# A change to a kernel

A Trainium2 kernel in raw Bass. Each change is traced through the code before it is run; then its result is given, and at the end why.

## The inputs

From the reference program:

~~~python
kernel_name = 'mk_adaln_d2_jaxref_r8_8c1278'
~~~

The reference program's inputs, by name, type and shape:

~~~text
L0_attn_x: float32 [8, 256, 128]
L0_attn_W_dkv: float32 [128, 32]
L0_attn_W_uk: float32 [32, 512]
L0_attn_W_uv: float32 [32, 512]
L0_attn_W_dq: float32 [128, 64]
L0_attn_W_uq: float32 [64, 512]
L0_attn_W_qr: float32 [64, 256]
L0_attn_W_kr: float32 [128, 32]
L0_attn_W_out: float32 [512, 128]
L0_attn_idx_wq: float32 [128, 256]
L0_attn_idx_wk: float32 [128, 64]
L0_attn_idx_w: float32 [4]
L0_attn_raw_delta: float32 [16]
L0_ffn_wqkv: float32 [2, 128, 1536]
L0_ffn_q_scale: float32 [2, 64]
L0_ffn_k_scale: float32 [2, 64]
L0_ffn_wo: float32 [2, 512, 128]
L0_ffn_ln_g: float32 [2, 128]
L0_ffn_ln_b: float32 [2, 128]
L0_ffn_w1: float32 [2, 128, 682]
L0_ffn_b1: float32 [2, 682]
L0_ffn_w2: float32 [2, 341, 128]
L0_ffn_b2: float32 [2, 128]
L0_c: float32 [8, 128]
L0_wmod: float32 [128, 768]
L1_attn_W_qkv: float32 [384, 128]
L1_attn_b_qkv: float32 [384]
L1_attn_W_out: float32 [128, 128]
L1_attn_b_out: float32 [128]
L1_ffn_gate_w: float32 [16, 128]
L1_ffn_expert_bias: float32 [16]
L1_ffn_w_gate: float32 [16, 128, 128]
L1_ffn_w_up: float32 [16, 128, 128]
L1_ffn_w_down: float32 [16, 128, 128]
L1_ffn_shared_gate_w: float32 [128, 128]
L1_ffn_shared_up_w: float32 [128, 128]
L1_ffn_shared_down_w: float32 [128, 128]
L1_c: float32 [8, 128]
L1_wmod: float32 [128, 768]
~~~

## The kernel

This version passes the check below. Parts that the changes do not touch are left out, as marked.

~~~python
import math
from contextlib import ExitStack
import numpy as np
import concourse.bass as bass
from concourse import mybir
F32 = mybir.dt.float32
BF16 = mybir.dt.bfloat16
U32 = mybir.dt.uint32
ALU = mybir.AluOpType
ACT = mybir.ActivationFunctionType
AX = mybir.AxisListType
P = 128
B, L, D = 8, 256, 128
NB = 2
PASSES = B // NB
NT = NB * L // P
W = NB * L
H, DH, DR, DC, DQ = 8, 64, 32, 32, 64
IH = 4
LW, RANKS = 64, 32
GT = L - LW
GP = 4
NG = GT // GP
GF = DC + 2 * DR
WIN = 64
HID = 341
SETUP = ("weights_loaded", "late_loaded", "cols_set", "setup_exp", "c_act_ready", "delta_ready", "delta_sin", "mod_mm", "absorb_mm",
         "setup_done", "dve_setup_step", "act_setup_step")
ACROSS = ("x_loaded", "y_stored")
HC = [128, 128, 85]
E1, TOPK = 16, 8
H1, D1 = 16, 8
WMAX = 192
EXCLUDED, FORWARD, TAKEN = -3.0e38, -1.0e30, -3.4e38
MASKED = -1.0e30
SCALE_A = float(DH + DR) ** -0.5
SCALE_1 = 1.0 / math.sqrt(D1)
ROUTE = 2.826
PACKED = {"ident": (P,), "mask_a": (P + WMAX,), "mask_w": (P + WMAX,), "mask_i": (LW + RANKS + WMAX,),
# ... lines 40 to 42 left out
PACKED_LOADS = 2
LN_AND_EXP = "natural_log_exp_and_others"
LN_SHIFT = 65536.0
def shape_constants():
# ... lines 47 to 55 left out
    rank = np.arange(LW, LW + RANKS).astype(f)[None, :] * np.tile(theta, 2)[:, None]
# ... lines 57 to 86 left out
    c["pick"] = np.tile(np.eye(E1, dtype=f), (3, 1))
# ... lines 88 to 90 left out
    def __init__(self, eng, sem):
        self.eng, self.sem, self.n = eng, sem, 0
    def mark(self, ins):
        ins.then_inc(self.sem, 1)
        self.n += 1
        return self.n
    def wait(self, n=None):
        self.eng.wait_ge(self.sem, self.n if n is None else n)
    def link(self, ins):
        self.mark(ins)
        self.wait()
def program(nc, A, out, idx_scratch, score_scratch):
    ctx = ExitStack()
    with ctx:
        def sb(name, shape, dt=F32):
            return ctx.enter_context(nc.sbuf_tensor(name, shape, dt))
        done = ctx.enter_context(nc.semaphore("pass_done"))
        go = {n: ctx.enter_context(nc.semaphore("go_" + n)) for n in ("sp", "act", "dve", "pe")}
        sems = {}
        def sig(name):
            if name not in sems:
                sems[name] = ctx.enter_context(nc.semaphore(name))
            return sems[name]
# ... lines 114 to 116 left out
        def weight(name, shape, to=loads):
            t = sb("w_" + name, shape)
            to.append((t[tuple(slice(None) for _ in shape)], A[name]))
            return t
# ... lines 121 to 125 left out
        def packed(name):
            first = sum(width[n] for n in list(PACKED)[:list(PACKED).index(name)])
            view = all_packed[:, first:first + width[name]]
            axes = "abc"[:len(PACKED[name])]
            return view.rearrange(f"p ({' '.join(axes)}) -> p {' '.join(axes)}", **dict(zip(axes, PACKED[name])))
        ident = packed("ident")
# ... lines 132 to 161 left out
        w1v = packed("w1v")
        b1v = packed("b1v")
        w1o = packed("w1o")
# ... lines 165 to 188 left out
        b1out = sb("b1out", [P, 1])
# ... lines 190 to 207 left out
        xT = sb("xT", [P, W])
        fT = sb("fT", [P, W])
        hT = sb("hT", [P, W])
        sh = sb("sh", [P, NB, L])
        mod = sb("mod", [P, 12, NB])
# ... lines 213 to 221 left out
        xc, sq, rstd = big[:, 0:W], big[:, W:2 * W], big[:, 2 * W:3 * W]
# ... lines 223 to 239 left out
        k1T, q1T = kto[:, 0:W], kto[:, W:2 * W]
        q_own = kto[:, 2 * W:6 * W].rearrange("p (s h n) -> p s h n", s=4, h=4)
# ... lines 242 to 252 left out
        v_own = wide[:, 0:NT * H1 * 32].rearrange("p (k g j n) -> p k g j n", k=NT, g=4, j=4)
        moe_g = wide[:, 2048:3072].rearrange("p (s n) -> p s n", s=2)
        moe_h = wide[:, 3072:4096].rearrange("p (s n) -> p s n", s=2)
        PT = sb("PT", [P, 4, 512])
# ... lines 257 to 265 left out
        rsm = sb("rsm", [P, 4 * NT + 8 * NT])
        combT = sb("combT", [E1, W])
        ps = ctx.enter_context(nc.psum_tensor("ps", [P, 8, 512], F32))
        def pass_end(eng, name):
            eng.drain().then_inc(done, 1)
            eng.wait_ge(go[name], 1)
            eng.sem_clear(go[name])
        def cols(k):
            return slice(P * k, P * k + P)
        def bcols(b):
            return slice(L * b, L * b + L)
        def keys(T):
            return P if T == 0 else WMAX
        def key_cols(b, T):
            return slice(L * b, L * b + P) if T == 0 else slice(L * b + LW, L * b + L)
        def SA(a, T, width):
            if a < 4 and a >= 2:
                first = GT * H + (a - 2) * H * (P + RANKS)
                flat = wide[:, first:first + H * width]
            else:
                flat = SAf[:, 2048 * T:2048 * T + H * width]
            return flat.rearrange("p (h n) -> p h n", h=H)
        def bc(ap, axis, n):
            v = ap.unsqueeze(axis)
            shape = list(v.shape)
            shape[axis] = n
            return v.broadcast_to(shape)
# ... lines 293 to 295 left out
        comb_rem = big[:, 1856:1920]
        y_tok = PT[:, 3, :].rearrange("p (k n) -> p k n", k=NT)
        combS = PT[0:3 * E1, 0, 0:W // 2].bitcast(BF16)
        ls1, rl1 = (t[:, 0:8, :].rearrange("p u h -> p (u h)") for t in (ls, rl))
        def probs1(u):
            return SAf[:, 1024 * (u % 4):1024 * (u % 4) + 1024].rearrange("p (e n) -> p e n", e=4)
        def turned_copy1(eng, u, which, done_):
            z = 2 * u + which
            eng.wait_ge(sig("l1_turned"), z + 1)
            if u >= 2:
                eng.wait_ge(sig("l1_pv"), u - 1)
            if which == 0:
                ins = eng.activation(PT[:, z % 4, :], ps[:, 4 + z % 3, :], ACT.Copy)
            else:
                ins = eng.tensor_copy(PT[:, z % 4, :], ps[:, 4 + z % 3, :])
            ins.then_inc(sig(done_), 1)
        def turn_bank(a, u):
            return (4, 5, 4, 5)[u] if a < 4 else (4, 5, 6, 5)[u]
        UNITS = {0: [(0, 0), (4, 0)], 1: [(0, 0), (0, 1), (4, 0), (4, 1)]}
        UNITS_BEFORE = [0, 2, 6, 8]
        block = ctx.enter_context(nc.Block())
        @block.sync
        def _(sp):
            for dst, src in loads:
                sp.dma_start(dst, src).then_inc(sig("weights_loaded"), 16)
            for dst, src in rows:
                n = dst.shape[-1] if len(dst.shape) == 2 else dst.shape[1] * dst.shape[2]
                flat = dst[:, :] if len(dst.shape) == 2 else dst[:, :, :].rearrange("p a n -> p (a n)")
                sp.dma_start(flat, src.to_broadcast([P, n])).then_inc(sig("weights_loaded"), 16)
            src = A["x"][0:NB, :, :].rearrange("b (t p) d -> p (b t) d", p=P)
            sp.dma_start(x_tok[:, :, :], src).then_inc(sig("x_loaded"), 16)
            for dst, src in late_loads:
                sp.dma_start(dst, src).then_inc(sig("late_loaded"), 16)
            sp.sem_inc(sig("y_stored"), 16)
            with sp.Fori(0, PASSES) as it:
                sp.wait_ge(sig("x_turned"), 1)
                src = A["x"][bass.ds(NB * it + NB, NB), :, :].rearrange("b (t p) d -> p (b t) d", p=P)
                sp.dma_start(x_tok[:, :, :], src).then_inc(sig("x_loaded"), 16)
                for b in range(NB):
                    sp.wait_ge(sig("top_ready"), 2 * b + 2)
# ... lines 336 to 343 left out
                def save_scores(b):
                    for n in range(3):
                        sp.wait_ge(sig("gsc_ready"), 3 * b + n + 1)
                        to = score_scratch[b, n, :].rearrange("(m q c) -> q m c", q=4, c=512)
                        sp.dma_start(to, gsc[:, n, :]).then_inc(sig("gsc_saved"), 16)
                def scores_back(b, T):
                    sp.wait_ge(sig("gsc_saved"), 48 * (b + 1))
                    sp.wait_ge(sig("hot_ready"), 2 * NB)
                    if b > 0:
                        sp.wait_ge(sig("gathT_mm"), 3 * NB)
                    for n in ([0] if T == 0 else [1, 2]):
                        p0 = LW if n == 0 else LW * (n - 1)
                        for t in range(GP):
                            own = score_scratch[b, n, :].rearrange("(t h g u r) -> t u g h r", t=GP, h=H, g=16, u=GP)
                            sp.dma_start(SA(2 * b + T, T, keys(T) + RANKS)[p0 + t:p0 + LW:GP, :, keys(T):], own[t, t])\
                              .then_inc(sig(f"gsc_back_{b}_{T}"), 16)
                def probs_out(b, T):
                    sp.wait_ge(sig("att_prob"), 2 * (2 * b + T + 1))
                    if b > 0:
                        sp.wait_ge(sig("xg_turned"), b)
                    for n in ([0] if T == 0 else [1, 2]):
                        p0 = LW if n == 0 else LW * (n - 1)
                        for t in range(GP):
                            sp.dma_start(xg[:, n, RANKS * t:RANKS * t + RANKS],
                                         SA(2 * b + T, T, keys(T) + RANKS)[p0 + t:p0 + LW:GP, :, keys(T):])\
                              .then_inc(sig(f"xg_loaded{T}"), 16)
# ... lines 370 to 388 left out
        def _(dve):
# ... lines 390 to 447 left out
            with dve.Fori(0, PASSES) as it:
                st = Steps(dve, sig("dve_step"))
                st.link(dve.tensor_copy(mod[:, :, :], modT[:, :, bass.ds(NB * it, NB)]))
                def layernorm(n, src, modulate):
                    for b in range(NB):
                        dve.wait_ge(sig("ln_mean"), 2 * n + b + 1)
                        dve.tensor_tensor(xc[:, bcols(b)], src[:, bcols(b)], ps[:, b, 0:L], ALU.subtract)\
                           .then_inc(sig("ln_centered"), 1)
                    dve.wait_ge(sig("ln_centered"), 2 * n + 2)
                    for b in range(NB):
                        dve.wait_ge(sig("ln_rstd"), 2 * n + b + 1)
                        st.link(dve.tensor_tensor(xc[:, bcols(b)], xc[:, bcols(b)], rstd[:, bcols(b)], ALU.mult))
                        modulate(b).then_inc(sig("ln_out"), 1)
                def by_batch(c, s, dst):
                    return lambda b: dve.tensor_scalar(dst[:, bcols(b)], xc[:, bcols(b)], mod[:, c, b:b + 1],
                                                       mod[:, s, b:b + 1], ALU.mult, ALU.add)
# ... lines 464 to 483 left out
                def tile_norm(a, T, width):
                    for half in range(2):
                        hs = slice(4 * half, 4 * half + 4)
                        dve.wait_ge(sig("att_exp"), 2 * a + half + 1)
                        st.link(dve.reciprocal(rl[:, a % 4, hs], ls[:, a % 4, hs]))
                        v = SA(a, T, width)[:, hs, :]
                        dve.tensor_tensor(v, v, bc(rl[:, a % 4, hs], 2, width), ALU.mult).then_inc(sig("att_prob"), 1)
                def tile_pt(a, T):
                    for u in range(len(UNITS[T])):
                        if u % 2:
                            dve.wait_ge(sig("pt_mm"), 12 * (a // 4) + UNITS_BEFORE[a % 4] + u + 1)
                            rows_ = P if UNITS[T][u][1] == 0 else LW
                            dve.tensor_copy(PT[0:rows_, u, :], ps[0:rows_, turn_bank(a, u), :]).then_inc(sig("pt_dve"), 1)
# ... lines 497 to 567 left out
                for b in range(NB):
# ... lines 569 to 572 left out
                    dve.scalar_tensor_tensor(xl, ps[:, 6, L:L + GT], mod[:, 2, b:b + 1], xl, ALU.mult, ALU.add)\
                       .then_inc(sig("x_updated"), 1)
                def shift(n, b):
                    f = fT[:, bcols(b)]
                    dve.tensor_copy(sh[0:64, b, :], f[0:64]).then_inc(sig("shifted"), 1)
                    dve.tensor_copy(sh[64:P, b, 1:L], f[64:P, 0:L - 1]).then_inc(sig("shifted"), 1)
                    dve.wait_ge(sig("shifted"), 4 * n + 2 * b + 2)
                dve.wait_ge(sig("x_updated"), 2)
                layernorm(1, xT[:, :], by_batch(4, 3, fT))
                for b in range(NB):
                    dve.wait_ge(sig("ln_out"), 2 + b + 1)
                    shift(0, b)
                for l in range(2):
# ... lines 586 to 604 left out
                    def normed_keys(k):
                        m = NT * l + k
                        dve.wait_ge(sig("rs_ready"), m + 1)
                        nt = nb[:, 14:16, :].rearrange("p u h -> p (u h)")
                        st.link(dve.tensor_tensor(nt, ssq[:, k, :], rs[:, k, :], ALU.mult))
                        st.link(dve.scalar_tensor_tensor(nt, nt, -0.5, rs[:, k, :], ALU.mult, ALU.mult))
                        st.link(dve.scalar_tensor_tensor(rs[:, k, :], nt, 1.5, rs[:, k, :], ALU.add, ALU.mult))
                        st.mark(dve.tensor_scalar(cqs[:, k, :], rs[:, k, 0:H], 8.0, None, ALU.mult))
                        kk = qk_own[k][:, 512:1024].rearrange("p (h n) -> p h n", h=H)
                        dve.wait_ge(sig("qk_added"), m + 1)
                        dve.tensor_tensor(kk, kk, bc(rs[:, k, H:], 2, DH), ALU.mult).then_inc(sig("qk_ready"), 1)
# ... lines 616 to 636 left out
                    def affine(b):
                        return dve.tensor_scalar(hT[:, bcols(b)], xc[:, bcols(b)], ln_gb[:, l, 0:1], ln_gb[:, l, 1:2],
                                                 ALU.mult, ALU.add)
# ... lines 640 to 646 left out
                    for b in range(NB):
                        dve.wait_ge(sig("f_down"), NB * l + b + 1)
                        f = fT[:, bcols(b)]
                        dve.scalar_tensor_tensor(f, ps[:, 6 + b, 0:L], b2[:, l:l + 1], f, ALU.add, ALU.add)\
                           .then_inc(sig("f_done"), 1)
                        dve.wait_ge(sig("f_done"), NB * l + b + 1)
                        if l == 0:
                            shift(2, b)
                        else:
                            dve.scalar_tensor_tensor(xT[:, bcols(b)], f, mod[:, 5, b:b + 1], xT[:, bcols(b)],
                                                     ALU.mult, ALU.add).then_inc(sig("x_updated"), 1)
                dve.wait_ge(sig("x_updated"), 4)
                layernorm(4, xT[:, :], by_batch(7, 6, hT))
                dve.wait_ge(sig("qk1_mm"), 2)
                dve.tensor_scalar(k1T, ps[:, 1, :], b1k[:, 0:1], None, ALU.add).then_inc(sig("k1_copied"), 1)
                for u in range(4 * NT):
                    dve.wait_ge(sig("l1_mm"), u + 1)
                    b0 = 2 * (u % 2)
                    st.link(dve.tensor_reduce(mx[:, u, 0:4].rearrange("p (g j) -> p g j", j=2),
                                              ps[:, b0:b0 + 2, :].rearrange("p g (j n) -> p g j n", j=2), AX.X, ALU.max))
                    dve.tensor_scalar(nb[:, u, 0:4], mx[:, u, 0:4], -SCALE_1, None, ALU.mult).then_inc(sig("l1_bias"), 1)
                    if u > 0:
                        turned_copy1(dve, u - 1, 1, "l1_pt_dve")
                turned_copy1(dve, u, 1, "l1_pt_dve")
                dve.wait_ge(sig("l1_exp"), 4 * NT)
                dve.reciprocal(rl1, ls1).then_inc(sig("l1_recip"), 1)
                dve.wait_ge(sig("l1_recip_wide"), 1)
                dve.wait_ge(sig("l1_pv"), 4 * NT)
                dve.tensor_tensor(hT[:, :], ps[:, 7, :], xc, ALU.mult).then_inc(sig("att1_ready"), 1)
                dve.wait_ge(sig("l1_out"), 1)
                for b in range(NB):
                    st.link(dve.tensor_scalar(xc[:, bcols(b)], ps[:, 1, bcols(b)], b1out[:, 0:1], mod[:, 8, b:b + 1],
                                              ALU.add, ALU.mult))
                    dve.tensor_tensor(xT[:, bcols(b)], xT[:, bcols(b)], xc[:, bcols(b)], ALU.add).then_inc(sig("x_updated"), 1)
                dve.wait_ge(sig("x_updated"), 6)
                layernorm(5, xT[:, :], by_batch(10, 9, hT))
                v4 = lambda ap: ap.rearrange("p (k e) -> p k e", e=E1)
                den, sc, sel, rep, msk, wgt = (rt[:, i, :] for i in range(6))
                dve.wait_ge(sig("route_exp"), 1)
                st.link(dve.tensor_scalar(den, den, 1.0, None, ALU.add))
                st.link(dve.reciprocal(sc, den))
                st.link(dve.tensor_tensor(v4(sel), v4(sc), bc(e_bias[:, :], 1, NT), ALU.add))
                for k in range(NT):
                    st.mark(dve.max(rsm[:, 8 * k:8 * k + 8], v4(sel)[:, k, :]))
                st.wait()
                for k in range(NT):
                    st.mark(dve.match_replace(v4(rep)[:, k, :], rsm[:, 8 * k:8 * k + 8], v4(sel)[:, k, :], TAKEN))
                st.wait()
                st.link(dve.tensor_tensor(msk, rep, sel, ALU.not_equal))
                st.link(dve.tensor_tensor(wgt, msk, sc, ALU.mult))
# ... lines 697 to 699 left out
                for s in range(3):
                    st.link(dve.tensor_copy(comb_part, comb_rem))
                    ins = dve.tensor_copy(comb3[:, :, s, :], v4(comb_part))
                    if s < 2:
                        st.mark(ins)
                        st.link(dve.tensor_tensor(comb_rem, comb_rem, comb_part, ALU.subtract))
                ins.then_inc(sig("comb_ready"), 1)
                for e in range(E1 + 1):
                    s = e % 2
# ... lines 709 to 713 left out
                    if e > 0:
                        st.link(ins)
                        dve.wait_ge(sig("e_comb"), e)
                        ins = dve.tensor_tensor(moe_h[:, s, :], moe_h[:, s, :], ps[:, 4 + s, :], ALU.mult)
                    ins.then_inc(sig("e_hidden"), 1)
                dve.wait_ge(sig("e_down"), E1 + 1)
                for b in range(NB):
                    dve.scalar_tensor_tensor(xT[:, bcols(b)], ps[:, 6, bcols(b)], mod[:, 11, b:b + 1], xT[:, bcols(b)],
                                             ALU.mult, ALU.add).then_inc(sig("x_updated"), 1)
                pass_end(dve, "dve")
        @block.scalar
        def _(act):
# ... lines 726 to 736 left out
            with act.Fori(0, PASSES) as it:
                st = Steps(act, sig("act_step"))
                act.preload_act_table_set(LN_AND_EXP)
                act.wait_ge(sig("x_turned"), 1)
                act.activation(xT[:, :], ps[:, 0, :], ACT.Copy).then_inc(sig("xT_copied"), 1)
                def layernorm(n):
                    for b in range(NB):
                        act.wait_ge(sig("ln_centered"), 2 * n + b + 1)
                        act.activation(sq[:, bcols(b)], xc[:, bcols(b)], ACT.Square).then_inc(sig("ln_squared"), 1)
                    for b in range(NB):
                        r = rstd[:, bcols(b)]
                        act.wait_ge(sig("ln_var"), 2 * n + b + 1)
                        st.link(act.activation(r, ps[:, 2 + b, 0:L], ACT.Ln, bias=eps_col[:, :]))
                        act.activation(r, r, ACT.Exp, scale=-0.5).then_inc(sig("ln_rstd"), 1)
                def tile_exp(a, T, width, scale):
                    for h in range(H):
                        if h % 4 == 0:
                            act.wait_ge(sig("att_bias"), 2 * a + h // 4 + 1)
                        v = SA(a, T, width)[:, h, :]
                        ins = act.activation(v, v, ACT.Exp, bias=nb[:, a % 4, h:h + 1],
                                             scale=SCALE_A if scale is None else scale[:, h:h + 1],
                                             accum_out=ls[:, a % 4, h:h + 1])
                        if h % 4 == 3:
                            ins.then_inc(sig("att_exp"), 1)
                def tile_pt(a, T):
                    for u in range(0, len(UNITS[T]), 2):
                        act.wait_ge(sig("pt_mm"), 12 * (a // 4) + UNITS_BEFORE[a % 4] + u + 1)
                        act.activation(PT[:, u, :], ps[:, turn_bank(a, u), :], ACT.Copy)\
                           .then_inc(sig("pt_act"), 1)
                def tile_out(a, dst):
                    act.wait_ge(sig("att_pv"), a + 1)
                    n = dst.shape[1]
                    act.activation(dst[:, :, cols(a % 4)], ps[:, 7, 0:n * P].rearrange("p (i n) -> p i n", i=n), ACT.Copy)\
                       .then_inc(sig("o_copied"), 1)
                layernorm(0)
                for i, (dst, bank) in enumerate(((kiT, 3), (qiT[:, 0, :], 4), (qiT[:, 1, :], 5))):
                    act.wait_ge(sig("a_proj"), i + 1)
                    act.activation(dst, ps[:, bank, :], ACT.Copy).then_inc(sig("a_copied"), 1)
                act.wait_ge(sig("a_proj"), 4)
                act.activation(cqT[:, :], ps[0:DQ, 2, :], ACT.Copy).then_inc(sig("a_copied"), 1)
                act.wait_ge(sig("kv_proj"), 1)
                kvp = ps[:, 6, 0:NT * (DC + DR)].rearrange("p (k n) -> p k n", k=NT)
# ... lines 779 to 790 left out
                def split_copy(i, src, n):
                    if n > 0:
                        act.wait_ge(sig("kv_split"), n)
                    act.activation(kv_part[i][:, :, :], src, ACT.Copy).then_inc(sig("kv_split"), 1)
# ... lines 795 to 799 left out
                def query_parts(k):
# ... lines 801 to 811 left out
                    act.activation(qa[k % 2][:, :, 0:DC], lat, ACT.Copy).then_inc(sig("q_latent"), 1)
                    act.activation(qb[k % 2][:, :, 0:DC], lat, ACT.Copy).then_inc(sig("q_latent"), 1)
                query_parts(0)
                split_copy(1, kv_rem[:, 0, :, :], 2)
                for k in range(NT):
# ... lines 817 to 827 left out
                    for i in range(2):
                        src = ps[0:GF, 3 + i, :].rearrange("p (h t) -> p t h", h=4)[:, p0:P, :]
                        act.activation(qbT[:, k // 2, t0:t1, 4 * i:4 * i + 4], src, ACT.Copy).then_inc(sig("qb_copied"), 1)
                for b in range(NB):
                    if b > 0:
                        act.wait_ge(sig("gsc_saved"), 48 * b)
                    for n in range(3):
# ... lines 835 to 838 left out
                        act.wait_ge(sig("gscore_mm"), 3 * b + n + 1)
                        act.activation(gsc[:, n, :], ps[:, (4, 2, 3)[n], :], ACT.Copy).then_inc(sig("gsc_ready"), 1)
                def gathered(b):
                    act.wait_ge(sig("xg_turned"), b + 1)
                    act.wait_ge(sig("pdiag_zero"), 1)
                    for t in range(GP):
                        part = slice(RANKS * t, RANKS * t + RANKS)
                        act.activation(pdiag[part, :, t, :], ps[part, 2, 0:3 * P].rearrange("p (j h) -> p j h", h=H),
                                       ACT.Copy).then_inc(sig("pdiag_ready"), 1)
                    if b > 0:
                        act.wait_ge(sig("a_out"), 2 * b)
# ... lines 850 to 854 left out
                for a in range(2 * NB + 2):
                    T = a % 2
# ... lines 857 to 865 left out
                for l in range(2):
                    def values(b, c):
                        act.wait_ge(sig("v_mm"), 6 * l + 3 * b + c + 1)
                        r = LW if c == 2 else P
                        act.activation(vt[0:r, b, c, :], ps[0:r, 4 + c % 2, :], ACT.Copy).then_inc(sig("v_copied"), 1)
                    def squares(k):
                        m = NT * l + k
                        act.wait_ge(sig("qk_mm"), m + 1)
                        if k >= 2:
                            act.wait_ge(sig("ssq_ready"), m - 1)
                        act.activation(SAf[:, 1024 * (k % 2):1024 * (k % 2) + 1024]
                                       .rearrange("p (s n) -> p s n", s=2),
                                       ps[:, 2 * (k % 2):2 * (k % 2) + 2, :], ACT.Square).then_inc(sig("qk_squared"), 1)
                    squares(0)
                    squares(1)
                    for k in range(NT):
# ... lines 882 to 894 left out
                        qt = ps[:, 6, :].rearrange("p (i n) -> p i n", i=4)
                        act.activation(q_half[0:DH, :, 0, cols(k)], qt[0:DH], ACT.Copy).then_inc(sig("q_copied"), 1)
                        act.activation(q_half[DH:P, :, 1, cols(k)], qt[DH:P], ACT.Copy).then_inc(sig("q_copied"), 1)
                        act.activation(kT[:, :, cols(k)], ps[:, 7, :].rearrange("p (i n) -> p i n", i=4), ACT.Copy)\
                           .then_inc(sig("k_copied"), 1)
# ... lines 900 to 910 left out
                    for c in range(3):
                        m = HC[c]
                        act.wait_ge(sig("f_g"), 3 * l + c + 1)
                        act.activation(PT[0:m, c, :], ps[0:m, 3 + c, :], ACT.Gelu, bias=b1[0:m, l, 1, c:c + 1])\
                           .then_inc(sig("f_gelu"), 1)
                    act.preload_act_table_set(LN_AND_EXP)
                layernorm(4)
                act.wait_ge(sig("qk1_mm"), 1)
                act.activation(q1T, ps[:, 0, :], ACT.Identity, bias=b1q[:, :]).then_inc(sig("q1_copied"), 1)
                act.wait_ge(sig("v1_mm"), 1)
                act.wait_ge(sig("v_zero"), 1)
                for j in range(4):
                    src = ps[:, 2, :].rearrange("p (k g j n) -> p k g j n", k=NT, g=4, j=4)
                    for k in range(NT):
                        act.activation(v_own[:, k, :, j, D1 * j:D1 * j + D1], src[:, k, :, j, :], ACT.Copy)\
                           .then_inc(sig("v1_copied"), 1)
                for u in range(4 * NT):
                    act.wait_ge(sig("l1_bias"), u + 1)
                    if u >= 4:
                        act.wait_ge(sig("l1_turned"), 2 * u - 6)
                    for e in range(4):
                        ins = act.activation(probs1(u)[:, e, :], ps[:, 2 * (u % 2) + e // 2, L * (e % 2):L * (e % 2) + L],
                                             ACT.Exp, bias=nb[:, u, e:e + 1], scale=SCALE_1,
                                             accum_out=ls1[:, H1 * (u // 4) + 4 * e + u % 4:H1 * (u // 4) + 4 * e + u % 4 + 1])
                    ins.then_inc(sig("l1_exp"), 1)
                    if u > 0:
                        turned_copy1(act, u - 1, 0, "l1_pt_act")
                turned_copy1(act, u, 0, "l1_pt_act")
                act.wait_ge(sig("l1_recip_turned"), 1)
                act.activation(combT[:, :], ps[0:H1, 0, :], ACT.Copy).then_inc(sig("l1_recip_copied"), 1)
                act.wait_ge(sig("l1_recip_mm"), 1)
                act.activation(xc, ps[:, 1, :], ACT.Copy).then_inc(sig("l1_recip_wide"), 1)
                layernorm(5)
                act.wait_ge(sig("route_mm"), 1)
                act.activation(rt[:, 0, :], ps[:, 7, 0:NT * E1], ACT.Exp, scale=-1.0).then_inc(sig("route_exp"), 1)
                for e in range(E1 + 1):
                    if e == 2:
                        act.wait_ge(sig("comb_turned"), 1)
                        act.activation(combS, ps[0:3 * E1, 7, :], ACT.Copy).then_inc(sig("comb_copied"), 1)
                    act.wait_ge(sig("e_gate"), e + 1)
                    if e >= 2:
                        act.wait_ge(sig("e_hidden"), e - 1)
                    act.activation(moe_g[:, e % 2, :], ps[:, e % 2, :], ACT.Silu).then_inc(sig("e_silu"), 1)
                act.wait_ge(sig("y_turned"), 1)
                act.activation(y_tok[:, :, :], ps[:, 7, :].rearrange("p (k n) -> p k n", k=NT), ACT.Copy).then_inc(sig("y_ready"), 1)
                pass_end(act, "act")
        @block.tensor
        def _(pe):
# ... lines 959 to 971 left out
            last.then_inc(sig("absorb_mm"), 1)
            mm(ps[:, 5, 0:1], w1o[:, :], b1v[:, :], start=True, stop=True).then_inc(sig("absorb_mm"), 1)
            pe.wait_ge(sig("c_act_ready"), 1)
            for j in range(12):
# ... lines 976 to 979 left out
            with pe.Fori(0, PASSES) as it:
# ... lines 981 to 984 left out
                last.then_inc(sig("x_turned"), 1)
                def layernorm(n, src, source=None, before=0, each=1):
                    for b in range(NB):
                        if source is not None:
                            pe.wait_ge(sig(source), before + each * (b + 1))
                        mm(ps[:, b, 0:L], mean_mat[:, :], src[:, bcols(b)], start=True, stop=True).then_inc(sig("ln_mean"), 1)
                    for b in range(NB):
                        pe.wait_ge(sig("ln_squared"), 2 * n + b + 1)
                        mm(ps[:, 2 + b, 0:L], mean_mat[:, :], sq[:, bcols(b)], start=True, stop=True).then_inc(sig("ln_var"), 1)
                    pe.wait_ge(sig("ln_out"), 2 * n + 2)
                def tile_scores(a, T, queries_of, keys_of):
                    k, n = a % 4, keys(T)
                    for h in range(H):
                        if a > 0 and h % 2 == 0:
                            pe.wait_ge(sig("att_evac"), 4 * a - 3 + h // 2)
                        last = mm(ps[:, h // 2, n * (h % 2):n * (h % 2) + n], queries_of(h, cols(k)),
                                  keys_of(h, key_cols(k // 2, T)), start=True, stop=True)
                        if h % 2:
                            last.then_inc(sig("att_mm"), 1)
                def tile_pt(a, T, width):
                    for u, (h0, c) in enumerate(UNITS[T]):
                        first, n = (0, P) if c == 0 else (P, LW)
                        pe.wait_ge(sig("att_prob"), 2 * a + h0 // 4 + 1)
                        if u == 2 and a < 4:
                            pe.wait_ge(sig("pt_act"), pt_act(a) + 1)
                        if u == 3:
                            pe.wait_ge(sig("pt_dve"), pt_act(a) + 1)
                        for i in range(4):
                            last = pe.transpose(ps[0:n, turn_bank(a, u), P * i:P * i + P],
                                                SA(a, T, width)[:, h0 + i, first:first + n], ident[:, :])
                        last.then_inc(sig("pt_mm"), 1)
                def pt_act(a):
                    return 6 * (a // 4) + UNITS_BEFORE[a % 4] // 2
# ... lines 1018 to 1036 left out
                for w, bank, r in ((w_ki[:, :], 3, P), (w_qi[:, 0:P], 4, P), (w_qi[:, P:], 5, P), (w_dq[:, :], 2, DQ)):
                    mm(ps[0:r, bank, :], w, hT[:, :], start=True, stop=True).then_inc(sig("a_proj"), 1)
                n = DC + DR
                for k in range(NT):
# ... lines 1041 to 1064 left out
                def queries_raw(k):
                    if k >= 2:
                        pe.wait_ge(sig("q2_log"), 2 * k - 2)
                        pe.wait_ge(sig("q_latent"), 2 * k - 2)
                    mm(ps[:, k % 2, :], cqT[:, cols(k)], w_q2[:, :], start=True, stop=True).then_inc(sig("q2_mm"), 1)
                def gather(b):
                    pe.wait_ge(sig("hot_ready"), 2 * b + 2)
                    for g in range(12):
                        if 12 * b + g >= 3:
                            pe.wait_ge(sig("gath_evac"), 12 * b + g - 2)
                        terms = [(kv_part[i][:, 2 * b, :], hot0[:, 512 * g:512 * g + 512]) for i in range(3)]
                        if g >= 8:
                            terms += [(kv_part[i][:, 2 * b + 1, :], hot1[:, 512 * (g - 8):512 * (g - 8) + 512])
                                      for i in range(3)]
                        for i, (l_, r_) in enumerate(terms):
                            last = mm(ps[0:GF, 5 + g % 3, :], l_, r_, start=(i == 0), stop=(i == len(terms) - 1))
                        last.then_inc(sig("gather_mm"), 1)
# ... lines 1082 to 1125 left out
                def gathered(b):
# ... lines 1127 to 1145 left out
                    if b > 0:
                        pe.wait_ge(sig("x_updated"), b)
                    for i in range(2):
                        last = mm(ps[:, 6, 0:L], w_vo4[:, i, :], oTa[:, i, bcols(b)], start=(i == 0), stop=(i == 1))
# ... lines 1150 to 1153 left out
                def scores0(a, T):
                    tile_scores(a, T, lambda h, c: qaT[:, h // 2, c], lambda h, c: kaT[:, h % 2, c])
                scores0(0, 0)
                for a in range(2 * NB + 2):
                    T = a % 2
# ... lines 1159 to 1173 left out
                for l in range(2):
                    def values(b, c):
                        n = 6 * l + 3 * b + c
                        if n > 0:
                            pe.wait_ge(sig("v_copied"), n)
                        pe.wait_ge(sig("shifted"), 8 * l + 2 * b + 2)
                        first, m = ((0, P), (LW, P), (L - LW, LW))[c]
                        mm(ps[0:m, 4 + c % 2, :], sh[:, b, first:first + m], wqkv[:, l, 1024:], start=True, stop=True)\
                          .then_inc(sig("v_mm"), 1)
                    def queries_keys(k):
                        m = NT * l + k
                        if k >= 2:
                            pe.wait_ge(sig("qk_parts"), 3 * (m - 1))
                            pe.wait_ge(sig("qk_squared"), m - 1)
                        pe.wait_ge(sig("shifted"), 8 * l + 2 * (k // 2) + 2)
                        x = sh[:, k // 2, P * (k % 2):P * (k % 2) + P]
                        bank = 2 * (k % 2)
                        mm(ps[:, bank, :], x, wqkv[:, l, 0:512], start=True, stop=True)
                        mm(ps[:, bank + 1, :], x, wqkv[:, l, 512:1024], start=True, stop=True).then_inc(sig("qk_mm"), 1)
# ... lines 1193 to 1214 left out
                    def values0(a, T):
                        b = (a % 4) // 2
                        tile_pv(a, T, DH, lambda h, c: vt[0:(P if c == 0 else LW), b, T + c, DH * h:DH * h + DH])
                    def scores2(a, T):
                        tile_scores(a, T, lambda h, c: q_half[:, h // 2, h % 2, c], lambda h, c: kT[:, h // 2, c])
                    def project2(b):
                        pe.wait_ge(sig("o_copied"), 4 + 4 * l + 2 * b + 2)
                        pe.wait_ge(sig("att_evac"), 4 * (4 + 4 * l + NT))
                        for i in range(4):
                            last = mm(ps[:, b, 0:L], wo[:, l, i, :], oT[:, i, bcols(b)], start=(i == 0), stop=(i == 3))
                        last.then_inc(sig("f_o"), 1)
# ... lines 1226 to 1240 left out
                    for c in range(3):
                        m, c0 = HC[c], P * c
                        mm(ps[0:m, 3 + c, :], w1[:, l, HID + c0:HID + c0 + m], hT[:, :], start=True, stop=True)\
                          .then_inc(sig("f_g"), 1)
                        mm(ps[0:m, c, :], w1[:, l, c0:c0 + m], hT[:, :], start=True, stop=True).then_inc(sig("f_a"), 1)
                    for b in range(NB):
                        for c in range(3):
                            m = HC[c]
                            pe.wait_ge(sig("f_hidden"), 3 * l + c + 1)
                            last = mm(ps[:, 6 + b, 0:L], w2[0:m, l, c, :], hh[0:m, c, bcols(b)], start=(c == 0), stop=(c == 2))
                        last.then_inc(sig("f_down"), 1)
                layernorm(4, xT[:, :], "x_updated", 2)
                mm(ps[:, 0, :], w1q[:, :], hT[:, :], start=True, stop=True).then_inc(sig("qk1_mm"), 1)
                mm(ps[:, 1, :], w1k[:, :], hT[:, :], start=True, stop=True).then_inc(sig("qk1_mm"), 1)
                for k in range(NT):
                    last = mm(ps[:, 2, cols(k)], hT[:, cols(k)], w1v[:, :], start=True, stop=True)
                last.then_inc(sig("v1_mm"), 1)
                def scores1(u):
                    k = u // 4
                    pe.wait_ge(sig("q_own"), u + 1)
                    if u >= 2:
                        pe.wait_ge(sig("l1_exp"), u - 1)
                    for e in range(4):
                        last = mm(ps[:, 2 * (u % 2) + e // 2, L * (e % 2):L * (e % 2) + L], q_own[:, u % 4, e, :],
                                  k1T[:, bcols(k // 2)], start=True, stop=True)
                    last.then_inc(sig("l1_mm"), 1)
                def turn1(u):
                    pe.wait_ge(sig("l1_exp"), u + 1)
                    for z in (2 * u, 2 * u + 1):
                        if z >= 3:
                            pe.wait_ge(sig("l1_pt_act" if (z - 3) % 2 == 0 else "l1_pt_dve"), (z - 3) // 2 + 1)
                        for i in range(4):
                            e, c = 2 * (z % 2) + i // 2, i % 2
                            last = pe.transpose(ps[:, 4 + z % 3, P * i:P * i + P], probs1(u)[:, e, P * c:P * c + P], ident[:, :])
                        last.then_inc(sig("l1_turned"), 1)
                def values1(u):
                    k, g = u // 4, u % 4
                    pe.wait_ge(sig("l1_pt_act"), u + 1)
                    pe.wait_ge(sig("l1_pt_dve"), u + 1)
                    for c in range(2):
                        for e in range(4):
                            z, i = 2 * u + e // 2, 2 * (e % 2) + c
                            last = mm(ps[32 * e:32 * e + 32, 7, cols(k)], v_own[:, 2 * (k // 2) + c, e, g, :],
                                      PT[:, z % 4, P * i:P * i + P], start=(g == 0 and c == 0), stop=(g == 3 and c == 1))
                    last.then_inc(sig("l1_pv"), 1)
                pe.wait_ge(sig("k1_copied"), 1)
                pe.wait_ge(sig("v1_copied"), 4 * NT)
                for u in range(4 * NT + 2):
                    if u < 4 * NT:
                        scores1(u)
                    if 0 < u <= 4 * NT:
                        turn1(u - 1)
                    if u > 1:
                        values1(u - 2)
                pe.wait_ge(sig("l1_recip"), 1)
                for k in range(NT):
                    last = pe.transpose(ps[0:H1, 0, cols(k)], rl1[:, H1 * k:H1 * k + H1], ident[:, :])
                last.then_inc(sig("l1_recip_turned"), 1)
                pe.wait_ge(sig("l1_recip_copied"), 1)
                mm(ps[:, 1, :], head_rows[:, :], combT[:, :], start=True, stop=True).then_inc(sig("l1_recip_mm"), 1)
                pe.wait_ge(sig("att1_ready"), 1)
                mm(ps[:, 1, :], w1o[:, :], hT[:, :], start=True, stop=True).then_inc(sig("l1_out"), 1)
                layernorm(5, xT[:, :], "x_updated", 4)
                for k in range(NT):
                    last = mm(ps[:, 7, E1 * k:E1 * k + E1], hT[:, cols(k)], gate_w[:, :], start=True, stop=True)
                last.then_inc(sig("route_mm"), 1)
                def expert_in(e):
                    s = e % 2
                    if e >= 2:
                        pe.wait_ge(sig("e_silu"), e - 1)
                    mm(ps[:, s, :], experts[:, 0, e, :], hT[:, :], start=True, stop=True).then_inc(sig("e_gate"), 1)
                    if e >= 2:
                        pe.wait_ge(sig("e_hidden"), e - 1)
                    mm(ps[:, 2 + s, :], experts[:, 1, e, :], hT[:, :], start=True, stop=True).then_inc(sig("e_up"), 1)
                def expert_weight(e):
                    mm(ps[:, 4 + e % 2, :], bc(pick_bf[:, e - 1], 1, P), combS, start=True, stop=True)\
                      .then_inc(sig("e_comb"), 1)
                def expert_out(e):
                    pe.wait_ge(sig("e_hidden"), e + 1)
                    mm(ps[:, 6, :], experts[:, 2, e, :], moe_h[:, e % 2, :], start=(e == 0), stop=(e == E1))\
                      .then_inc(sig("e_down"), 1)
# ... lines 1322 to 1333 left out
                for e in range(1, E1 + 1):
                    expert_out(e)
                    if e + 2 <= E1:
                        expert_in(e + 2)
                        expert_weight(e + 2)
                pe.wait_ge(sig("x_updated"), 8)
                for k in range(NT):
                    last = pe.transpose(ps[:, 7, cols(k)], xT[:, cols(k)], ident[:, :])
# ... lines 1342 to 1344 left out
        def _(pool):
            pool.wait_ge(sig("setup_done"), 1)
            with pool.Fori(0, PASSES) as it:
# ... lines 1348 to 1353 left out
                for k in range(NT):
                    T = k % 2
# ... lines 1356 to 1384 left out
                pool.wait_ge(sig("qk_added"), 2 * NT)
                pool.memset(v_own[:, :, :, :, :], 0.0).then_inc(sig("v_zero"), 1)
                pool.wait_ge(sig("q1_copied"), 1)
                for u in range(4 * NT):
# ... lines 1389 to 1391 left out
                    pool.tensor_tensor(q_own[:, u % 4, :, :], bc(q1T[:, cols(k)], 1, 4),
                                       bc(own_head[:, g::4], 2, P), ALU.mult).then_inc(sig("q_own"), 1)
                pool.drain().then_inc(done, 1)
                pool.wait_ge(done, 5)
# ... lines 1396 to 1404 left out
def lay_out(a):
# ... lines 1406 to 1422 left out
    o["delta_col"] = np.tile(n["L0_attn_raw_delta"], GF // (DR // 2)).reshape(GF, 1)
# ... lines 1424 to 1448 left out
    both = [np.concatenate([n[f"L1_ffn_shared_{name}_w"][None], n["L1_ffn_w_" + name]], 0)
            for name in ("gate", "up", "down")]
# ... lines 1451 to 1453 left out
def kernel(**inputs):
# ... lines 1455 to 1458 left out
    A = {k: nc.dram_tensor("in_" + k, v.shape, mybir.dt.from_np(v.dtype), kind="ExternalInput").ap()
         for k, v in arrays.items()}
    out = nc.dram_tensor("out_x", (B, L, D), F32, kind="ExternalOutput").ap()
    idx = nc.dram_tensor("idx_scratch", (NB, GT * RANKS), BF16, kind="Internal").ap()
    scores = nc.dram_tensor("score_scratch", (NB, 3, P * 512), F32, kind="Internal").ap()
# ... lines 1464 to 1467 left out
~~~

## The check

Each version is built for the chip and then run in the instruction-level simulator with its race detector on. The run must end, and the outputs must be finite and agree with the reference within bounds. A version can fail by a data race, a semaphore race, a deadlock, NaN or inf, wrong values, a read of memory that it has not written, or a refusal by the build. The simulator fills memory that was never written with NaN and refuses most reads of bytes that still belong to an earlier tile. The race detector takes semaphore waits and drains, with what follows from them, as order. Queue order serves between TensorE's matmuls and transposes, except in the row-tile case below; on another engine it does not order a compute instruction's write after an earlier compute instruction's read, whatever the distance. It also counts as data races, when nothing orders them, two engines on one PSUM bank and 32-partition quadrant, reads included; two matmuls from different row tiles of one tiling mode into one bank and quadrant; and two Pool instructions in which different Q7 cores both read or both write the same 16 partitions, the cores being counted from each operand's start partition. A wait on an engine's compute instruction covers its earlier compute instructions. Most reads of SBUF or PSUM bytes last written under another tensor's name are refused, padding included.

## Change 1, to the kernel above

~~~diff
--- before.py
+++ after.py
@@ -305,9 +305,9 @@
             if u >= 2:
                 eng.wait_ge(sig("l1_pv"), u - 1)
             if which == 0:
-                ins = eng.activation(PT[:, z % 4, :], ps[:, 4 + z % 3, :], ACT.Copy)
+                ins = eng.activation(PT[:, z % 4, :], ps[:, 4 + z % 2, :], ACT.Copy)
             else:
-                ins = eng.tensor_copy(PT[:, z % 4, :], ps[:, 4 + z % 3, :])
+                ins = eng.tensor_copy(PT[:, z % 4, :], ps[:, 4 + z % 2, :])
             ins.then_inc(sig(done_), 1)
         def turn_bank(a, u):
             return (4, 5, 4, 5)[u] if a < 4 else (4, 5, 6, 5)[u]
@@ -659,7 +659,22 @@
                 layernorm(4, xT[:, :], by_batch(7, 6, hT))
                 dve.wait_ge(sig("qk1_mm"), 2)
                 dve.tensor_scalar(k1T, ps[:, 1, :], b1k[:, 0:1], None, ALU.add).then_inc(sig("k1_copied"), 1)
+                for b in range(NB):
+                    st.mark(dve.tensor_tensor(rsm[:, b:b + 1], mod[:, 8, b:b + 1], b1out[:, 0:1], ALU.mult))
+                st.wait()
+                for b in range(NB):
+                    dve.tensor_scalar(xT[:, bcols(b)], xT[:, bcols(b)], rsm[:, b:b + 1], None, ALU.add)\
+                       .then_inc(sig("bias_added"), 1)
+                def tile_recip(k):
+                    dve.wait_ge(sig("l1_exp"), 4 * k + 4)
+                    r = slice(H1 * k, H1 * k + H1)
+                    dve.reciprocal(rl1[:, r], ls1[:, r]).then_inc(sig("l1_recip"), 1)
+                def recip_row(k):
+                    dve.wait_ge(sig("l1_recip_turned"), k + 1)
+                    dve.tensor_copy(combT[:, cols(k)], ps[0:H1, 6, cols(k)]).then_inc(sig("l1_recip_copied"), 1)
                 for u in range(4 * NT):
+                    if u % 4 == 3 and u > 4:
+                        recip_row(u // 4 - 1)
                     dve.wait_ge(sig("l1_mm"), u + 1)
                     b0 = 2 * (u % 2)
                     st.link(dve.tensor_reduce(mx[:, u, 0:4].rearrange("p (g j) -> p g j", j=2),
@@ -667,17 +682,22 @@
                     dve.tensor_scalar(nb[:, u, 0:4], mx[:, u, 0:4], -SCALE_1, None, ALU.mult).then_inc(sig("l1_bias"), 1)
                     if u > 0:
                         turned_copy1(dve, u - 1, 1, "l1_pt_dve")
+                    if u % 4 == 0 and u > 0:
+                        tile_recip(u // 4 - 1)
+                tile_recip(NT - 1)
                 turned_copy1(dve, u, 1, "l1_pt_dve")
-                dve.wait_ge(sig("l1_exp"), 4 * NT)
-                dve.reciprocal(rl1, ls1).then_inc(sig("l1_recip"), 1)
+                recip_row(NT - 1)
                 dve.wait_ge(sig("l1_recip_wide"), 1)
                 dve.wait_ge(sig("l1_pv"), 4 * NT)
-                dve.tensor_tensor(hT[:, :], ps[:, 7, :], xc, ALU.mult).then_inc(sig("att1_ready"), 1)
-                dve.wait_ge(sig("l1_out"), 1)
-                for b in range(NB):
-                    st.link(dve.tensor_scalar(xc[:, bcols(b)], ps[:, 1, bcols(b)], b1out[:, 0:1], mod[:, 8, b:b + 1],
-                                              ALU.add, ALU.mult))
-                    dve.tensor_tensor(xT[:, bcols(b)], xT[:, bcols(b)], xc[:, bcols(b)], ALU.add).then_inc(sig("x_updated"), 1)
+                for b in range(NB):
+                    dve.tensor_tensor(hT[:, bcols(b)], ps[:, 7, bcols(b)], xc[:, bcols(b)], ALU.mult)\
+                       .then_inc(sig("att1_ready"), 1)
+                dve.wait_ge(sig("bias_added"), NB)
+                for b in range(NB):
+                    dve.wait_ge(sig("l1_out"), b + 1)
+                    xb = xT[:, bcols(b)]
+                    dve.scalar_tensor_tensor(xb, ps[:, 2 * b, 0:L], mod[:, 8, b:b + 1], xb, ALU.mult, ALU.add)\
+                       .then_inc(sig("x_updated"), 1)
                 dve.wait_ge(sig("x_updated"), 6)
                 layernorm(5, xT[:, :], by_batch(10, 9, hT))
                 v4 = lambda ap: ap.rearrange("p (k e) -> p k e", e=E1)
@@ -921,9 +941,8 @@
                 act.wait_ge(sig("v_zero"), 1)
                 for j in range(4):
                     src = ps[:, 2, :].rearrange("p (k g j n) -> p k g j n", k=NT, g=4, j=4)
-                    for k in range(NT):
-                        act.activation(v_own[:, k, :, j, D1 * j:D1 * j + D1], src[:, k, :, j, :], ACT.Copy)\
-                           .then_inc(sig("v1_copied"), 1)
+                    act.activation(v_own[:, :, :, j, D1 * j:D1 * j + D1], src[:, :, :, j, :], ACT.Copy)\
+                       .then_inc(sig("v1_copied"), 1)
                 for u in range(4 * NT):
                     act.wait_ge(sig("l1_bias"), u + 1)
                     if u >= 4:
@@ -936,8 +955,6 @@
                     if u > 0:
                         turned_copy1(act, u - 1, 0, "l1_pt_act")
                 turned_copy1(act, u, 0, "l1_pt_act")
-                act.wait_ge(sig("l1_recip_turned"), 1)
-                act.activation(combT[:, :], ps[0:H1, 0, :], ACT.Copy).then_inc(sig("l1_recip_copied"), 1)
                 act.wait_ge(sig("l1_recip_mm"), 1)
                 act.activation(xc, ps[:, 1, :], ACT.Copy).then_inc(sig("l1_recip_wide"), 1)
                 layernorm(5)
@@ -1260,18 +1277,19 @@
                     pe.wait_ge(sig("q_own"), u + 1)
                     if u >= 2:
                         pe.wait_ge(sig("l1_exp"), u - 1)
-                    for e in range(4):
-                        last = mm(ps[:, 2 * (u % 2) + e // 2, L * (e % 2):L * (e % 2) + L], q_own[:, u % 4, e, :],
-                                  k1T[:, bcols(k // 2)], start=True, stop=True)
+                    for e in (0, 2, 1, 3):
+                        r = slice(64 * (e // 2), 64 * (e // 2) + 64)
+                        last = mm(ps[:, 2 * (u % 2) + e // 2, L * (e % 2):L * (e % 2) + L], q_own[r, u % 4, e, :],
+                                  k1T[r, bcols(k // 2)], start=True, stop=True)
                     last.then_inc(sig("l1_mm"), 1)
                 def turn1(u):
                     pe.wait_ge(sig("l1_exp"), u + 1)
                     for z in (2 * u, 2 * u + 1):
-                        if z >= 3:
-                            pe.wait_ge(sig("l1_pt_act" if (z - 3) % 2 == 0 else "l1_pt_dve"), (z - 3) // 2 + 1)
+                        if z >= 2:
+                            pe.wait_ge(sig("l1_pt_act" if z % 2 == 0 else "l1_pt_dve"), z // 2)
                         for i in range(4):
                             e, c = 2 * (z % 2) + i // 2, i % 2
-                            last = pe.transpose(ps[:, 4 + z % 3, P * i:P * i + P], probs1(u)[:, e, P * c:P * c + P], ident[:, :])
+                            last = pe.transpose(ps[:, 4 + z % 2, P * i:P * i + P], probs1(u)[:, e, P * c:P * c + P], ident[:, :])
                         last.then_inc(sig("l1_turned"), 1)
                 def values1(u):
                     k, g = u // 4, u % 4
@@ -1283,23 +1301,31 @@
                             last = mm(ps[32 * e:32 * e + 32, 7, cols(k)], v_own[:, 2 * (k // 2) + c, e, g, :],
                                       PT[:, z % 4, P * i:P * i + P], start=(g == 0 and c == 0), stop=(g == 3 and c == 1))
                     last.then_inc(sig("l1_pv"), 1)
+                def recip_turn(k):
+                    pe.wait_ge(sig("l1_recip"), k + 1)
+                    if k > 0:
+                        pe.wait_ge(sig("l1_recip_copied"), k)
+                    pe.transpose(ps[0:H1, 6, cols(k)], rl1[:, H1 * k:H1 * k + H1], ident[:, :])\
+                      .then_inc(sig("l1_recip_turned"), 1)
                 pe.wait_ge(sig("k1_copied"), 1)
-                pe.wait_ge(sig("v1_copied"), 4 * NT)
                 for u in range(4 * NT + 2):
                     if u < 4 * NT:
                         scores1(u)
                     if 0 < u <= 4 * NT:
                         turn1(u - 1)
+                    if u == 2:
+                        pe.wait_ge(sig("v1_copied"), 4)
                     if u > 1:
                         values1(u - 2)
-                pe.wait_ge(sig("l1_recip"), 1)
-                for k in range(NT):
-                    last = pe.transpose(ps[0:H1, 0, cols(k)], rl1[:, H1 * k:H1 * k + H1], ident[:, :])
-                last.then_inc(sig("l1_recip_turned"), 1)
-                pe.wait_ge(sig("l1_recip_copied"), 1)
+                    if u % 4 == 2 and u > 4:
+                        recip_turn(u // 4 - 1)
+                    if u == 4 * NT:
+                        recip_turn(NT - 1)
+                pe.wait_ge(sig("l1_recip_copied"), NT)
                 mm(ps[:, 1, :], head_rows[:, :], combT[:, :], start=True, stop=True).then_inc(sig("l1_recip_mm"), 1)
-                pe.wait_ge(sig("att1_ready"), 1)
-                mm(ps[:, 1, :], w1o[:, :], hT[:, :], start=True, stop=True).then_inc(sig("l1_out"), 1)
+                for b in range(NB):
+                    pe.wait_ge(sig("att1_ready"), b + 1)
+                    mm(ps[:, 2 * b, 0:L], w1o[:, :], hT[:, bcols(b)], start=True, stop=True).then_inc(sig("l1_out"), 1)
                 layernorm(5, xT[:, :], "x_updated", 4)
                 for k in range(NT):
                     last = mm(ps[:, 7, E1 * k:E1 * k + E1], hT[:, cols(k)], gate_w[:, :], start=True, stop=True)
~~~

### Trace

1. The diff, hunk by hunk.
 - `turned_copy1`: the source bank goes from `4 + z % 3` (banks 4, 5, 6) to `4 + z % 2` (banks 4, 5).
 - DVE before the loop: `rsm[:, b:b+1] = mod8 * b1out`, then `xT += rsm` on the new semaphore `bias_added`; `tile_recip` and `recip_row` are defined (bank 6, `combT`).
 - DVE loop: per-tile reciprocals replace the single one. `hT` is written per batch, and `x_updated` comes from one fused instruction reading `ps[:, 2*b, 0:L]`.
 - ACT: 4 `v1_copied` increments replace 16; the `combT` copy is removed.
 - PE: `scores1` uses 64-row slices in order 0, 2, 1, 3; `turn1` uses two banks and new waits; `recip_turn` is added; the `v1_copied` wait moves from before the loop to `u == 2`; the output projection is split over banks 0 and 2.

2. Turn banks. Does `turn1` wait for the right copy? For z = 2 it waits `l1_pt_act` 1, the copy of z = 0 from bank 4. For z = 3 it waits `l1_pt_dve` 1, the copy of z = 1 from bank 5. For z = 31 it waits `l1_pt_dve` 15, the copy of z = 29. Each is the previous user of its bank. The copies read `4 + z % 2`, which matches, so this closes on `z // 2`.

3. Bias folding. `xT` was last read by layernorm 4: by PE, covered by DVE's `ln_mean` waits, and by DVE's subtract, covered by `ln_centered` reaching 2n + 2. `rsm` is linked before use by `st.wait()`. The algebra (ps + b1out)·mod8 + xT equals ps·mod8 + (xT + b1out·mod8). The `bias_added` wait for NB precedes the fused update. How `bias_added` is cleared between passes is in left-out lines.

4. Reciprocal chain, by DVE and PE trips. DVE u = 4 runs `tile_recip(0)` with `l1_exp` 4, which ACT reaches at u = 3. PE u = 6 runs `recip_turn(0)`, waiting `l1_recip` 1. DVE u = 7 runs `recip_row(0)`. PE u = 10 waits `l1_recip_copied` 1, given at DVE u = 7. PE u = 14 waits 2, given at DVE u = 11. PE u = 16 runs `recip_turn(3)`, waiting copied 3 (DVE u = 15) and `l1_recip` 4, which `tile_recip(NT - 1)` gives after the DVE loop. Before that, `turn1(15)` needs `l1_exp` 16 and the copies of unit 14, made at u = 15 by ACT and DVE. No cycle. Bank 6 alternates PE write and DVE read under `l1_recip_turned` and `l1_recip_copied`, and turns no longer use it. PE's final wait is 4 = NT copies, so the count agrees.

5. Row tiles in `scores1`. Are the dropped rows zero? `q_own` is `q1T` times `own_head[:, g::4]`, so slot e is head 4e + g. With D1 = 8 its rows start at 32e + 8g: e = 0, 1 lie in rows 0–63 and e = 2, 3 in 64–127, provided `own_head` is the head indicator its name gives. The slices `64 * (e // 2)` keep them. Banks: e = 0, 1 go to bank 2(u%2), e = 2, 3 to the next, so one row tile per bank always. The Trainium skill's PSUM page forbids different row tiles in one bank at the same time; here they never share one. Closed.

6. ACT's merged `v_own` copy: destination and source are partition plus k, g, n, three free dimensions, and cover the same elements as the four `k` copies did. The count is 4 for j = 0..3, and PE now waits 4. Values are not read before `values1(0)`, which comes after that wait at u = 2. The SBUF side closes.

7. The PSUM side of the same move. The source of those copies is `ps[:, 2, :]`, written by `mm(ps[:, 2, cols(k)], hT..., w1v...)`. The removed `pe.wait_ge(sig("v1_copied"), 4 * NT)` also kept later writes off bank 2. Who writes bank 2 next? `scores1(u)` writes banks `2 * (u % 2) + e // 2`: u = 0 uses banks 0 and 1; u = 1 uses banks 2 and 3.

8. Does anything else order `scores1(1)` after ACT's four reads? Run PE:
 - Before the loop it waits only `k1_copied` 1, which DVE gives after `qk1_mm` 2 and reading bank 1. No link to ACT's bank 2 reads.
 - u = 0: `scores1(0)` waits `q_own` 1. `turn1`, `values1` do not run.
 - u = 1: `scores1(1)` comes first in the body, waits `q_own` 2, and `if u >= 2` skips the `l1_exp` wait. Its four matmuls then issue to banks 2 and 3.
 - Only after them does `turn1(0)` wait `l1_exp` 1, which would have implied the ACT copies; the new `v1_copied` wait is one trip later still.

9. Does `q_own` 2 imply `v1_copied` 4? Pool waits `qk_added`, issues the `v_own` memset (`v_zero`), then waits `q1_copied` 1. ACT marks `q1_copied` before its own `v1_mm` and `v_zero` waits and before the four copies. So Pool can produce `q_own` 1 and 2 while ACT is still copying. Three lines inside Pool's loop are left out; the printed waits give no such order. In the kernel before, PE itself held the `v1_copied` wait ahead of `scores1(0)`, which carried this ordering.

10. Consequence. PE writes bank 2, all four quadrants, while ACT reads bank 2 on all partitions, and no semaphore orders the pair. The PSUM page calls a TensorE write against a ScalarE read in one bank and quadrant a collision, and the overwrite could also destroy v. DVE's `tensor_reduce` of banks 2 and 3 at u = 1 follows `l1_mm` 2, so it too may meet ACT's reads of bank 2.

11. Remaining places. Output projection: bank 0's last exp (u = 14) and bank 2's (u = 15) are covered by `turn1(15)` waiting `l1_exp` 16. Bank 7 reads in DVE follow `l1_pv` 16. In layernorm 5, mean b = 1 writes bank 1, whose ACT read finished before `att1_ready`. Variance b = 0 writes bank 2 after `ln_squared`, which follows DVE's `x_updated` 6. `x_updated` totals are unchanged. All close.

12. Weighing: the chains of steps 2–6 and 11 hold. The fault is `scores1(1)` overwriting bank 2 with no wait on ACT's v copies, unordered on every schedule, reported before any value is compared. The forecast is a data race on PSUM bank 2.

Verdict before the run: it fails with a data race (chance of passing: 4 in 100).

### Result

The version failed with a data race.

~~~text
PsumBankConflict: PSUM bank conflict (core 0): PE WRITE(ps) and the earlier Activation READ(ps) both use PSUM bank 2, partitions 0-31, and nothing orders them: the earlier instruction is Activation instruction #317 and engine PE is only synchronized with Activation instructions through #313.
Prior Instruction I-2026 : ACT Activation out=[dt.float32@wide_set+120:[[6144, 128], [128, 16], [1, 8]]] in=[dt.float32@ps_set+1048:[[4096, 128], [32, 16], [1, 8]], 0, 1, 0] func=ActivationFunctionType.Copy  update:S[v1_copied]++1
Current Instruction I-3686 :  PE Matmult wait:S[q_own]>=2 out=[dt.float32@ps_set+1024:[[4096, 128], [1, 256]]] in=[dt.float32@kto_set:[[4096, 64], [1, 256]], dt.float32@kto_set+1536:[[4096, 64], [1, 128]]] start_tensor_calc=True stop_tensor_calc=True tile_size=(64, 128) tile_position=(0, 0) 
~~~

## Trying a fix

Steps 7 to 9 found this. The Activation read #317 starts at ps_set+1048, so it is the j = 3 copy from bank 2; PE's write at ps_set+1024 with `q_own` at 2 is `scores1(1)`. The `v1_copied` wait must precede that call.

~~~diff
--- before.py
+++ after.py
@@ -1310,10 +1310,10 @@
                 pe.wait_ge(sig("k1_copied"), 1)
                 for u in range(4 * NT + 2):
+                    if u == 1:
+                        pe.wait_ge(sig("v1_copied"), 4)
                     if u < 4 * NT:
                         scores1(u)
                     if 0 < u <= 4 * NT:
                         turn1(u - 1)
-                    if u == 2:
-                        pe.wait_ge(sig("v1_copied"), 4)
                     if u > 1:
                         values1(u - 2)
~~~

All four bank 2 reads now end before `scores1(1)`, while `scores1(0)` may still run ahead on banks 0 and 1. The count stays 4, and the copies wait on `v1_mm` and `v_zero`, neither of which needs `scores1(1)`, so no cycle forms. `values1(0)` stays covered. The remaining risk is a fault the first stop hid, such as earlier readers of `rsm` or `combT`, or the clearing of `bias_added`, in left-out lines. The printed waits favour a pass. Chance of passing: 88 in 100.

The patched version passed the check.

The run confirms that holding `scores1(1)` until `v1_copied` 4 closes the race; the patched version was not run on a chip. It cures the fault and gives up only the overlap of `scores1(1)` with ACT's v copies, while `scores1(0)` stays ahead of the wait. The try's "must precede that call" is too strong: v could instead use bank 7, next written by `values1(0)`. No run tested the change's other hunks alone.

## Why change 1 failed

The rule comes from the message and the PSUM page of the Trainium skill: a TensorE write and a ScalarE read of one bank and quadrant at once raise `PSUM_COLLISION`, and colliding reads return wrong data. In the kernel before, `pe.wait_ge(sig("v1_copied"), 4 * NT)` stood ahead of `scores1(0)`. A chip would be harmed whenever the two overlap, or whenever the scores land before the v read (not run).

The trace in hindsight. The forecast was right, and steps 7 to 9 decided it. Step 10's "all four quadrants" holds for the 128-partition outputs of the two matmuls that write bank 2 (e = 0 and 1; e = 2 and 3 write bank 3); the message lists partitions 0-31. Step 5 leaned on the name `own_head`, whose lines are left out; step 9 had three Pool lines left out. The message settles step 9, since it finds PE synchronized with ACT only through #313, short of the last copy. The passing run of the patched version bears out step 5, and also the chains of steps 2 to 4, 6 and 11, for the simulator only. Step 10's DVE overlap was possible in the failing version, not run; the patched version closes it too, because `l1_mm` 2 now follows PE's wait for the copies.

To carry over. When a wait on a PSUM evacuation is moved later, list every access by another engine to that bank and quadrant, reads included, that the wait held back at its old position and no longer does, not only the consumers of the copied data.
